# A change to a kernel

A Trainium2 kernel in raw Bass. Each change is traced through the code before it is run; then its result is given, and at the end why.

## The inputs

From the reference program:

~~~python
kernel_name = 'mk_audio_tower_d1_tok_audfeat1024_r4_80f5b6'
~~~

The reference program's inputs, by name, type and shape:

~~~text
x: float32 [32, 256, 256]
L0_tok_h0: float32 [8]
L0_attn_W: float32 [768, 256]
L0_attn_b: float32 [768]
L0_ffn_w1: float32 [1024, 256]
L0_ffn_conv_w: float32 [1024, 1, 3]
L0_ffn_conv_b: float32 [1024]
L0_ffn_w2: float32 [256, 1024]
~~~

## The kernel

This version passes the check below. Parts that the changes do not touch are left out, as marked.

~~~python
from contextlib import ExitStack
import concourse.bass as bass
from concourse import mybir
F32 = mybir.dt.float32
BF16 = mybir.dt.bfloat16
ALU = mybir.AluOpType
ACT = mybir.ActivationFunctionType
AX_X = mybir.AxisListType.X
P = 128
B, N, C = 32, 256, 256
L1, T = 131, 69
TAPS = 8
NH, HS = 16, 16
F = 1024
CK, FK = C // P, F // P
GB = 4
NG = B // GB
W = GB * T
HB = 4
VW = 32
PARTS = ((0, 0), (0, 1), (0, 2), (1, 0), (1, 1), (2, 0))
KS = len(PARTS) * HS
KM = KS + 3
MAGIC = 12582912.0
EPS = 1e-5
XR = 2 * GB
RES = 4
def build(nc, x, h0, attn_wT, bqk, bv, w1T, w2T, conv_w, conv_b, taps_at, ident, mask_q, mask_k, out):
    with ExitStack() as ctx:
        def sb(name, shape, dt=F32):
            return ctx.enter_context(nc.sbuf_tensor(name, shape, dt))
        def sem(name):
            return ctx.enter_context(nc.semaphore(name))
        h0_b = sb("h0_b", [P, TAPS])
        at_sb = sb("at_sb", [P, 2 * (N + T)])
        filt = sb("filt", [P, 2 * (N + T)])
        TT = sb("TT", [P, 2, T])
        wT = sb("wT", [P, CK, 3 * C])
        bqk_sb = sb("bqk_sb", [P, 4])
        bqk_sc = sb("bqk_sc", [P, 4])
# ... lines 41 to 45 left out
        cw = sb("cw", [P, FK, 3])
# ... lines 47 to 52 left out
        ones = sb("ones", [P, P])
# ... lines 54 to 64 left out
        xT = sb("xT", [P, CK, W])
        qkf = sb("qkf", [P, 4, W])
# ... lines 67 to 93 left out
        dg = sb("dg", [T, GB, T])
        rb = sb("rb", [P, W])
        hid = sb("hid", [P, RES, GB, T])
        rt = sb("rt", [P, RES, GB, T])
# ... lines 98 to 109 left out
        pair = [ctx.enter_context(nc.psum_tensor(f"pair{i}", [P, 2, 512], F32)) for i in range(4)]
        bank = [pair[i // 2][:, i % 2] for i in range(8)]
        parts_dram = nc.dram_tensor("parts_dram", (2, 3, 4, P, W), BF16, kind="Internal").ap()
        max_dram = nc.dram_tensor("max_dram", (2, 3, NH * GB, T), BF16, kind="Internal").ap()
# ... lines 114 to 143 left out
        qk_pe = sem("qk_pe")
        qk_f = sem("qk_f")
# ... lines 146 to 152 left out
        v_done = sem("v_done")
# ... lines 154 to 163 left out
        oT_done = sem("oT_done")
        o_pe = sem("o_pe")
        o_rinv = sem("o_rinv")
        o_att = sem("o_att")
# ... lines 168 to 178 left out
        xqT_done = sem("xqT_done")
        dg_done = sem("dg_done")
        rb_pe = sem("rb_pe")
        rb_done = sem("rb_done")
        f1_pe = sem("f1_pe")
        hid_done = sem("hid_done")
        cv_mid = sem("cv_mid")
        rt_done = sem("rt_done")
        cv_left = sem("cv_left")
        cv_right = sem("cv_right")
        sl_done = sem("sl_done")
        table = sem("table")
        amx_done = sem("amx_done")
        amxT_pe = sem("amxT_pe")
        f_scale = sem("f_scale")
        s2_pe = sem("s2_pe")
        u_done = sem("u_done")
        hq_done = sem("hq_done")
        f2_pe = sem("f2_pe")
        res_done = sem("res_done")
        out_saved = sem("out_saved")
        x_in = [sem(f"x_in{i}") for i in range(XR)]
        def wait(eng, name, value):
            if not isinstance(value, int) or value > 0:
                eng.wait_ge(name, value)
        def steps(eng, step):
            for s in range(3):
                step(s, s % 2)
            with eng.Fori(0, (NG - 4) // 2) as r:
                step(2 * r + 3, 1, True)
                step(2 * r + 4, 0, True)
            for s in range(NG - 1, NG + 2):
                step(s, s % 2)
        def has(s, mid):
            return (True, True, True) if mid else (s < NG, 1 <= s <= NG, s >= 2)
        block = ctx.enter_context(nc.Block())
        @block.sync
        def _(sp):
            def load_x(g, par):
                for j in range(GB):
                    k = GB * par + j
                    sp.dma_start(xin[:, k], x[GB * g + j].rearrange("(p c) d -> p c d", c=2)).then_inc(x_in[k], 16)
# ... lines 221 to 223 left out
            sp.dma_start(idf[:], ident).then_inc(c_ident, 16)
            sp.dma_start(wT[:], attn_wT.rearrange("(c p) n -> p c n", p=P)).then_inc(c_attn, 16)
            sp.dma_start(bqk_sb[:], bqk).then_inc(c_attn, 16)
            sp.dma_start(bv_b[:], bv[None, :].broadcast_to((T, C))).then_inc(c_attn, 16)
# ... lines 228 to 230 left out
            sp.dma_start(w1_raw[:], w1T.rearrange("(c p) n -> p c n", p=P)).then_inc(c_w1, 16)
            sp.dma_start(cw[:], conv_w).then_inc(c_w1, 16)
            sp.dma_start(cb[:], conv_b).then_inc(c_w1, 16)
            sp.dma_start(w2_raw[:], w2T.rearrange("(c p) n -> p c n", p=P)).then_inc(c_w2, 16)
# ... lines 235 to 265 left out
        def _(pe):
# ... lines 267 to 276 left out
            def keep_clock(bk, n):
                for _ in range(n):
                    pe.matmul(bk[:, 0:P], ones[:], ones[:], start=True, stop=True, skip_group_check=True)
            def tokens(g, par, j):
                pe.wait_ge(x_in[GB * par + j], 8 * (g - par) + 16)
                if j == 0:
                    wait(pe, v_done, GB * g)
                    wait(pe, o_att, GB * (g - 1))
                if j == 1:
                    wait(pe, qk_f, 4 * g)
                    wait(pe, oT_done, GB * (g - 1))
                if j >= 2:
                    wait(pe, y_kept, GB * g + j - 1)
                for c in range(2):
                    mm = pe.matmul(bank[j % 2][0:T, 0:C], TT[:, c], xin[:, GB * par + j, c], start=c == 0, stop=c == 1)
                mm.then_inc(y_pe, 1)
            def turn_xn(g, h):
                wait(pe, xn_done, GB * g + 2 * h + 2)
                wait(pe, y_kept, GB * (g + 1))
                for jj in range(2):
                    for c in range(CK):
                        at = (jj * CK + c) * T
                        mm = pe.transpose(bank[h][:, at:at + T], xn[:, 2 * h + jj, c * P:(c + 1) * P], idf[0:T, 0:T])
                mm.then_inc(xT_pe, 1)
            def scores_t(g, par, j):
                for u in range(2):
                    wait(pe, p_done, 8 * g + 2 * j + u - 1)
                    if j == 0 and u == 0:
                        wait(pe, s_max, 8 * (g + 1))
                        wait(pe, mT_done, g + 1)
                        wait(pe, m_rows, 16 * (g + 1))
                    score_unit(g, par, j, u, k6, q6, P, mk, st_pe)
            def score_unit(g, par, j, u, left, right, rows, mask, done):
                for hb in range(2):
                    bk = pair[1 + u][:, hb]
                    pe.matmul(bk[0:T, 0:HB * T], idm[:], mask[:], start=True, stop=False, skip_group_check=True)
                    for i in range(HB):
                        h = 8 * u + HB * hb + i
                        mm = pe.matmul(bk[0:T, i * T:(i + 1) * T], left[0:rows, par, h, j * T:(j + 1) * T],
                                       right[0:rows, par, h, j * T:(j + 1) * T], start=False, stop=i == HB - 1,
                                       skip_group_check=True)
                mm.then_inc(done, 1)
            def values(g, par, j, qk_so_far):
                wait(pe, p_done, 8 * g + 2 * j + 2)
                wait(pe, oT_done, GB * g + j)
                wait(pe, qk_f, qk_so_far)
                for h in range(NH):
                    q = h % 4
                    mm = pe.matmul(bank[1][VW * q:VW * (q + 1), (h // 4) * T:(h // 4 + 1) * T], v[:, par, j, h],
                                   pT[:, j % 2, h], start=True, stop=True, tile_position=(0, VW * q))
                mm.then_inc(oT_pe, 1)
            def turn_o(g, j, v_so_far):
                wait(pe, oT_done, GB * g + j + 1)
                wait(pe, o_att, GB * g + j)
                wait(pe, v_done, v_so_far)
                for i in range(NH // 4):
                    mm = pe.transpose(bank[0][0:T, i * P:(i + 1) * P], oT[:, i], idf[:])
                mm.then_inc(o_pe, 1)
            def turn_xq(g):
                wait(pe, xq_done, g + 1)
                wait(pe, res_done, GB * g)
                bk = bank[6].bitcast(BF16)
                for j in range(GB):
                    for c in range(CK):
                        at = (j * CK + c) * (T + 1)
                        mm = pe.transpose(bk[:, at:at + T], xq[:, j, c * P:(c + 1) * P], idb[0:T, 0:T])
                mm.then_inc(xqT_pe, 1)
            def spread_rb(g):
                wait(pe, dg_done, g + 1)
                pe.matmul(bank[7][:, 0:W], ones[0:T, :], dg[:].rearrange("p b t -> p (b t)"),
                          start=True, stop=True).then_inc(rb_pe, 1)
            def project(g, m):
                if m == 0:
                    wait(pe, xT_done, 2 * g + 2)
                if m > 0:
                    wait(pe, qk_f, 4 * g + m)
                for c in range(CK):
                    mm = pe.matmul(bank[1][:, 0:W], wT[:, c, m * P:(m + 1) * P], xT[:, c], start=c == 0, stop=c == 1)
                mm.then_inc(qk_pe, 1)
                if m > 0:
                    wait(pe, v_done, GB * g + m)
                for c in range(CK):
                    mm = pe.matmul(bank[0][0:T, 0:C], xT[:, c, m * T:(m + 1) * T], wT[:, c, 2 * C:3 * C],
                                   start=c == 0, stop=c == 1)
                mm.then_inc(v_pe, 1)
            def scores(g, par, j, u):
                wait(pe, s_max, 8 * g + 2 * j + u - 1)
                if j == 0 and u == 0:
                    wait(pe, q_stacked, 16 * 2 * len(PARTS) * (g + 1))
                    wait(pe, p_done, 8 * g)
                score_unit(g, par, j, u, q6, k6, KS, mq, s_pe)
            def turn_m(g):
                wait(pe, m_parts, 4 * (g + 1))
                wait(pe, s_max, 8 * (g + 1))
                pe.sem_inc(passed, 1)
                bk = bank[4].bitcast(BF16)
                for i in range(3):
                    mm = pe.transpose(bk[0:NH * GB, i * (T + 1):i * (T + 1) + T], mp[:, i], idb[0:T, 0:T])
                mm.then_inc(mT_pe, 1)
            def hidden(g, m):
                if m == 0:
                    wait(pe, xqT_done, g + 1)
                if m == 1:
                    wait(pe, rb_done, g + 1)
                if m >= 2:
                    wait(pe, hid_done, FK * g + m - 1)
                for c in range(CK):
                    mm = pe.matmul(bank[6 + m % 2][:, 0:W], w1q[:, c, m * P:(m + 1) * P], xqT[:, c], start=c == 0, stop=c == 1)
                mm.then_inc(f1_pe, 1)
            def turn_amx(g):
                wait(pe, amx_done, g + 1)
                wait(pe, hid_done, FK * (g + 1))
                for j in range(GB):
                    mm = pe.transpose(bank[6][0:T, j * P:(j + 1) * P], amx[:, j * T:(j + 1) * T], idf[:])
                mm.then_inc(amxT_pe, 1)
            def spread_s2(g):
                wait(pe, f_scale, 5 * (g + 1))
                pe.matmul(bank[7][:, 0:W], ones[0:T, :], dg2[:].rearrange("p b t -> p (b t)"),
                          start=True, stop=True).then_inc(s2_pe, 1)
            def down(g, j):
                if j == 0 or j == 2:
                    wait(pe, hq_done, 2 * g + j // 2 + 1)
                if j == 1:
                    wait(pe, hq_done, 2 * g + 2)
                if j >= 2:
                    wait(pe, res_done, GB * g + j - 1)
                for m in range(FK):
                    mm = pe.matmul(bank[6 + j % 2][0:T, 0:C], hq[:, m, j * T:(j + 1) * T], w2q[:, m], start=m == 0, stop=m == FK - 1)
                mm.then_inc(f2_pe, 1)
            def step(s, par, mid=False):
                front, attend, ffn = has(s, mid)
                a, d, e = s, s - 1, s - 2
                if front:
                    for j in range(GB):
                        tokens(a, par, j)
                if attend:
                    for n in range(3):
                        scores(d, 1 - par, n // 2, n % 2)
                if not mid and s == 0:
                    wait(pe, c_attn, 80)
                if ffn:
                    wait(pe, res_done, GB * e)
                    keep_clock(bank[7], W1)
                if front:
                    turn_xn(a, 0)
                    turn_xn(a, 1)
                for n in range(3, 5):
                    if attend:
                        scores(d, 1 - par, n // 2, n % 2)
                    if front:
                        project(a, n - 3)
                if ffn:
                    turn_xq(e)
                    spread_rb(e)
                if not mid and s == 2:
                    wait(pe, c_w1q, 3)
                for m in range(FK):
                    if ffn:
                        hidden(e, m)
                    if attend and m < 3:
                        scores(d, 1 - par, (m + 5) // 2, (m + 5) % 2)
                    if front and m < 2:
                        project(a, m + 2)
                    if attend and m == 4:
                        turn_m(d)
                if not mid and s == 1:
                    wait(pe, c_wabs, 2)
                    pe.matmul(bank[6][:, 0:2], ones[:], wsum[:], start=True, stop=True).then_inc(c_wsum, 1)
                if not mid and s == 2:
                    wait(pe, c_w2q, 3)
                if attend:
                    wait(pe, s_max, 8 * (d + 1))
                    keep_clock(bank[2], W2)
                    scores_t(d, 1 - par, 0)
                    wait(pe, qk_f, 4 * (a + 1) if front else 4 * NG)
                    keep_clock(bank[1], W3)
                if ffn:
                    turn_amx(e)
                for j in range(1, GB + 2):
                    if attend and j < GB:
                        scores_t(d, 1 - par, j)
                    if attend and 1 <= j <= GB:
                        values(d, 1 - par, j - 1, 4 * (a + 1) if front else 4 * NG)
                    if ffn and j == 1:
                        spread_s2(e)
                    if attend and j >= 2:
                        turn_o(d, j - 2, GB * (a + 1) if front else GB * NG)
                    if ffn and j >= 4:
                        down(e, j - 4)
                for j in range(2, GB):
                    if ffn:
                        down(e, j)
            steps(pe, step)
        @block.scalar
        def _(act):
            wait(act, c_TT_pe, 2)
            for c in range(2):
                act.copy(TT[:, c], bank[2 + c][:, 0:T]).then_inc(c_TT, 1)
            def keep_y(a, ap_, j):
                wait(act, y_pe, GB * a + j + 1)
                if j == 0:
                    wait(act, h1_done, GB * (a - 1))
                act.copy(y[:, ap_, j], bank[j % 2][0:T, 0:C]).then_inc(y_kept, 1)
            def keep_xT(a, h):
                wait(act, xT_pe, 2 * a + h + 1)
                if h == 0:
                    wait(act, v_pe, GB * a)
                src = bank[h][:, 0:2 * CK * T].rearrange("p (b c t) -> p c b t", c=CK, t=T)
                dst = xT[:, :, 2 * h * T:2 * (h + 1) * T].rearrange("p c (b t) -> p c b t", t=T)
                act.copy(dst, src).then_inc(xT_done, 1)
            def keep_xq(e):
                wait(act, xqT_pe, e + 1)
                wait(act, f1_pe, FK * e)
                src = bank[6].bitcast(BF16)[:, 0:GB * CK * (T + 1)].rearrange("p (b c t) -> p c b t", c=CK, t=T + 1)[:, :, :, 0:T]
                for c in range(CK):
                    ins = act.copy(xqT[:, c].rearrange("p (b t) -> p b t", t=T), src[:, c])
                ins.then_inc(xqT_done, 1)
                wait(act, rb_pe, e + 1)
                wait(act, hid_done, FK * e)
                act.copy(rb[:], bank[7][:, 0:W]).then_inc(rb_done, 1)
            def conv(e, m):
                wait(act, hid_done, FK * e + m + 1)
                if m == 0:
                    wait(act, hq_done, 2 * e)
                    wait(act, cv_right, FK * e)
                if m >= RES:
                    wait(act, cv_right, FK * e + m - RES + 1)
                k = m % RES
                h_in = hid[:, k].rearrange("p b t -> p (b t)")
                act.activation(sl[:, m], h_in, ACT.Identity, bias=cb[:, m:m + 1],
                               scale=cw[:, m, 1:2]).then_inc(cv_mid, 1)
                act.activation(rt[:, k].rearrange("p b t -> p (b t)"), h_in, ACT.Copy, scale=cw[:, m, 2:3]).then_inc(rt_done, 1)
            def silu_table(e):
                wait(act, table, e)
                act.activation(unused[:], idf[0:1, 0:1], ACT.Silu).then_inc(table, 1)
            def silu(e, half_):
                wait(act, cv_right, FK * e + FK // 2 * (half_ + 1))
                cs = slice(FK // 2 * half_, FK // 2 * (half_ + 1))
                act.activation(sl[:, cs], sl[:, cs], ACT.Silu).then_inc(sl_done, 1)
            def keep_m(d):
                wait(act, mT_pe, d + 1)
                wait(act, m_saved, 16 * d)
                act.copy(mT[:], bank[4].bitcast(BF16)[0:NH * GB, 0:3 * (T + 1)].rearrange("p (i t) -> p i t", t=T + 1)[:, :, 0:T]).then_inc(mT_done, 1)
            def keep_qkv(a, ap_, m):
                wait(act, qk_pe, 4 * a + m + 1)
                if m == 0:
                    wait(act, part_3, a)
                    wait(act, rest_1, a)
                act.activation(qkf[:, m], bank[1][:, 0:W], ACT.Identity, bias=bqk_sc[:, m:m + 1],
                               scale=0.25 if m < 2 else 1.0).then_inc(qk_f, 1)
                wait(act, v_pe, GB * a + m + 1)
                if m == 0:
                    wait(act, oT_pe, GB * (a - 1))
                act.copy(v[0:T, ap_, m, :, 0:HS], bank[0][0:T, 0:C].rearrange("p (h d) -> p h d", d=HS)).then_inc(v_done, 1)
            def exponentials(d, j):
                for u in range(2):
                    wait(act, st_pe, 8 * d + 2 * j + u + 1)
                    if u == 0:
                        wait(act, oT_pe, GB * d + j - 1)
                    act.activation(pT[0:T, j % 2, 8 * u:8 * u + 2 * HB].rearrange("p (k h) t -> p k (h t)", k=2),
                                   pair[1 + u][0:T, :, 0:HB * T], ACT.Exp).then_inc(p_done, 1)
            def keep_o(d, j):
                wait(act, oT_pe, GB * d + j + 1)
                wait(act, o_pe, GB * d + j)
                act.copy(oT[:].rearrange("p a t -> p (a t)"), bank[1][:, 0:W]).then_inc(oT_done, 1)
            def sum_weights():
                scratch = sl[:].rearrange("p a t -> p (a t)")[:, 0:CK * F]
                wait(act, c_w1, 48)
                act.activation(scratch, w1_raw[:].rearrange("p c n -> p (c n)"), ACT.Abs, accum_out=wsum[:, 0:1]).then_inc(c_wabs, 1)
                wait(act, c_w2, 16)
                wait(act, c_wabs, 1)
                act.activation(scratch, w2_raw[:].rearrange("p c n -> p (c n)"), ACT.Abs, accum_out=wsum[:, 1:2]).then_inc(c_wabs, 1)
            def step(s, par, mid=False):
# ... lines 550 to 556 left out
                        wait(act, c_zero, 3)
                if ffn:
                    silu_table(e)
                if front:
                    keep_xT(a, 0)
                    keep_xT(a, 1)
                    keep_qkv(a, par, 0)
                    keep_qkv(a, par, 1)
                if ffn:
                    keep_xq(e)
                for m in range(FK):
                    if ffn:
                        conv(e, m)
                    if front and m < 2:
                        keep_qkv(a, par, m + 2)
                    if attend and m == 4:
                        keep_m(d)
                    if ffn and m == FK // 2 + 1:
                        silu(e, 0)
                if ffn:
                    silu(e, 1)
                if not mid and s == 0:
# ... lines 579 to 587 left out
        def _(dve):
            wait(dve, c_small, 32)
            for t in range(TAPS):
# ... lines 591 to 594 left out
                if t:
                    ins.then_inc(c_hit, 1)
                    wait(dve, c_hit, t)
                    dve.tensor_tensor(filt[:], filt[:], hit, ALU.add).then_inc(c_filt, 1)
                else:
                    ins.then_inc(c_filt, 1)
            wait(dve, c_ident, 16)
            dve.tensor_copy(idb[:], idf[:]).then_inc(c_idb, 1)
            wait(dve, c_ones, 1)
            dve.tensor_scalar(idm[:], idf[:, 0:T], 1.0, None, ALU.mult).then_inc(c_idb, 1)
            wait(dve, c_attn, 80)
            dve.tensor_copy(mq[:], stage_m[:, 0]).then_inc(c_mask, 1)
            dve.tensor_copy(mk[:], stage_m[:, 1]).then_inc(c_mask, 1)
            dve.tensor_scalar(bqk_sc[:, 0:2], bqk_sb[:, 0:2], 0.25, None, ALU.mult)
            dve.tensor_copy(bqk_sc[:, 2:4], bqk_sb[:, 2:4]).then_inc(c_bq, 1)
            def front_stats(g, par, j):
                wait(dve, y_kept, GB * g + j + 1)
                wait(dve, y_mean, GB * (g - 1) + j + 1)
                dve.bn_stats(y_st[:, j], y[:, par, j]).then_inc(y_stat, 1)
            def front_means(g, h):
                wait(dve, y_stat, GB * g + 2 * h + 2)
                wait(dve, xn_done, GB * g)
                dve.sem_inc(passed, 1)
                for j in range(2 * h, 2 * h + 2):
                    dve.bn_aggr(y_mv[:, j], y_st[:, j]).then_inc(y_mean, 1)
            def front_norm(g, par, h):
                wait(dve, y_rstd, 2 * g + h + 1)
                if h == 0:
                    wait(dve, xT_pe, 2 * g)
                for j in range(2 * h, 2 * h + 2):
                    dve.tensor_scalar(xn[:, j], y[:, par, j], y_mv[:, j, 0:1], y_rs[:, j:j + 1],
                                      ALU.subtract, ALU.mult).then_inc(xn_done, 1)
            def attend_out(g, par, j):
                wait(dve, o_pe, GB * g + j + 1)
                o = bank[0][0:T, :].rearrange("p (h w) -> p h w", w=VW)
                wait(dve, o_att, GB * g + j)
                dve.reciprocal(rinv[:], o[:, :, HS]).then_inc(o_rinv, 1)
                wait(dve, o_rinv, GB * g + j + 1)
                wait(dve, h1_done, GB * (g - 1) + j + 1)
                dve.tensor_tensor(att[:, j].rearrange("p (h d) -> p h d", d=HS), o[:, :, 0:HS],
                                  rinv[:].unsqueeze(2).broadcast_to((T, NH, HS)), ALU.mult).then_inc(o_att, 1)
            def attend_stats(g, par, j):
                wait(dve, h1_done, GB * g + j + 1)
                wait(dve, h_mean, GB * (g - 1) + j + 1)
                dve.bn_stats(h_st[:, j], h1[:, par, j]).then_inc(h_stat, 1)
            def attend_means(g):
                wait(dve, h_stat, GB * (g + 1))
                wait(dve, x2_done, GB * g)
                dve.sem_inc(passed, 1)
                for j in range(GB):
                    dve.bn_aggr(h_mv[:, j], h_st[:, j]).then_inc(h_mean, 1)
            def attend_norm(g, par):
                wait(dve, h_rstd, g + 1)
                wait(dve, xs_done, GB * g)
                for j in range(GB):
                    dve.tensor_scalar(x2[:, j], h1[:, par, j], h_mv[:, j, 0:1], h_rs[:, j:j + 1],
                                      ALU.subtract, ALU.mult).then_inc(x2_done, 1)
            def largest(g):
                wait(dve, x2_done, GB * (g + 1))
                wait(dve, a_scale, 4 * g)
                dve.tensor_reduce(am[:], x2[:], AX_X, ALU.max, apply_absolute_value=True).then_inc(x2_max, 1)
            def scales(g):
                wait(dve, x2_max, g + 1)
                dve.tensor_scalar(amc[:], am[:], EPS, None, ALU.max).then_inc(a_scale, 1)
                wait(dve, a_scale, 4 * g + 1)
                dve.reciprocal(ars[:], amc[:]).then_inc(a_scale, 1)
                dve.tensor_scalar(arw[:], amc[:], 1.0 / 127.0, wmean[0:T, 0:1], ALU.mult, ALU.mult).then_inc(a_scale, 1)
                wait(dve, a_scale, 4 * g + 2)
                wait(dve, xs_done, GB * g)
                dve.tensor_scalar(asc[:], ars[:], 127.0, None, ALU.mult).then_inc(a_scale, 1)
                wait(dve, a_scale, 4 * g + 3)
                wait(dve, rb_pe, g)
                dve.tensor_tensor(dg[:], idf[0:T, 0:T].unsqueeze(1).broadcast_to((T, GB, T)),
                                  arw[:].unsqueeze(2).broadcast_to((T, GB, T)), ALU.mult).then_inc(dg_done, 1)
            def attend_round(g):
                wait(dve, xs_done, GB * (g + 1))
                wait(dve, xqT_pe, g)
                dve.tensor_scalar(xq[:], xs[:], MAGIC, None, ALU.subtract).then_inc(xq_done, 1)
            def split_1(g):
                wait(dve, qk_f, 4 * (g + 1))
                wait(dve, parts_saved, 48 * g)
                dve.tensor_copy(part[0][:], qkf[:]).then_inc(part_1, 1)
            def split_2(g):
                wait(dve, rest_1, g + 1)
                wait(dve, parts_saved, 48 * g)
                dve.tensor_copy(part[1][:], qkr[:]).then_inc(part_2, 1)
            def maxima(g, j, u):
                wait(dve, s_pe, 8 * g + 2 * j + u + 1)
                if j == 0 and u == 0:
                    wait(dve, m_parts, 4 * g)
                dve.tensor_reduce(mx[:, 8 * u:8 * u + 2 * HB, j].rearrange("p (k h) -> p k h", k=2),
                                  pair[1 + u][0:T, :, 0:HB * T].rearrange("p k (h t) -> p k h t", t=T),
                                  AX_X, ALU.max).then_inc(s_max, 1)
            def max_parts(g):
                m = mx[:].rearrange("p h b -> p (h b)")
                r = mxr[:].rearrange("p h b -> p (h b)")
                wait(dve, s_max, 8 * (g + 1))
                wait(dve, mT_pe, g)
                dve.tensor_scalar(mp[:, 0], m, -1.0, None, ALU.mult).then_inc(m_parts, 1)
                wait(dve, m_parts, 4 * g + 1)
                dve.scalar_tensor_tensor(out=r, in0=m, scalar=-1.0, in1=mp[:, 0], op0=ALU.mult, op1=ALU.subtract).then_inc(m_parts, 1)
                wait(dve, m_parts, 4 * g + 2)
                dve.tensor_copy(mp[:, 1], r).then_inc(m_parts, 1)
                wait(dve, m_parts, 4 * g + 3)
                dve.tensor_tensor(mp[:, 2], r, mp[:, 1], ALU.subtract).then_inc(m_parts, 1)
            def dequant(g, m):
                k = m % RES
                wait(dve, f1_pe, FK * g + m + 1)
                if m == 0:
                    wait(dve, rb_done, g + 1)
                    wait(dve, cv_right, FK * g)
                if m >= RES:
                    wait(dve, cv_right, FK * g + m - RES + 1)
                dve.tensor_tensor(hid[:, k].rearrange("p b t -> p (b t)"), bank[6 + m % 2][:, 0:W], rb[:], ALU.mult).then_inc(hid_done, 1)
            def left_tap(g, m):
                k = m % RES
                wait(dve, cv_mid, FK * g + m + 1)
                c = sl[:, m].rearrange("p (b t) -> p b t", t=T)
                dve.scalar_tensor_tensor(out=c[:, :, 1:T], in0=hid[:, k, :, 0:T - 1], scalar=cw[:, m, 0:1],
                                         in1=c[:, :, 1:T], op0=ALU.mult, op1=ALU.add).then_inc(cv_left, 1)
            def chunk_max(g):
                wait(dve, sl_done, 2 * (g + 1))
                wait(dve, amxT_pe, g)
                dve.tensor_reduce(amx[:], sl[:].rearrange("p m t -> p t m"), AX_X, ALU.max, apply_absolute_value=True).then_inc(amx_done, 1)
            def ffn_scale(g):
                wait(dve, amxT_pe, g + 1)
                wait(dve, f_scale, 5 * g)
                dve.tensor_reduce(a2[:], bank[6][0:T, 0:GB * P].rearrange("p (b n) -> p b n", n=P), AX_X, ALU.max).then_inc(f_scale, 1)
                wait(dve, f_scale, 5 * g + 1)
                dve.tensor_scalar(a2c[:], a2[:], EPS, None, ALU.max).then_inc(f_scale, 1)
                wait(dve, f_scale, 5 * g + 2)
                dve.reciprocal(a2r[:], a2c[:]).then_inc(f_scale, 1)
                wait(dve, res_done, GB * g)
                dve.tensor_scalar(a2w[:], a2c[:], 1.0 / 127.0, wmean[0:T, 1:2], ALU.mult, ALU.mult).then_inc(f_scale, 1)
                wait(dve, f_scale, 5 * g + 3)
                wait(dve, s2_pe, g)
                dve.scalar_tensor_tensor(out=dg2[:], in0=idf[0:T, 0:T].unsqueeze(1).broadcast_to((T, GB, T)), scalar=127.0,
                                         in1=a2r[:].unsqueeze(2).broadcast_to((T, GB, T)), op0=ALU.mult,
                                         op1=ALU.mult).then_inc(f_scale, 1)
            def ffn_round(g, h):
                two = slice(2 * h * T, 2 * (h + 1) * T)
                if h == 0:
                    wait(dve, s2_pe, g + 1)
                    wait(dve, amx_done, g + 1)
                    wait(dve, f2_pe, GB * g)
                dve.tensor_tensor(sl[:, :, two], sl[:, :, two], bank[7][:, two].unsqueeze(1).broadcast_to((P, FK, 2 * T)),
                                  ALU.mult).then_inc(u_done, 1)
                wait(dve, u_done, 2 * g + h + 1)
                dve.tensor_scalar(hq[:, :, two], sl[:, :, two], MAGIC, MAGIC, ALU.add, ALU.subtract).then_inc(hq_done, 1)
            def result(g, par, j):
                wait(dve, f2_pe, GB * g + j + 1)
                if j == 0:
                    wait(dve, f_scale, 5 * (g + 1))
                    wait(dve, out_saved, 16 * g)
                dve.scalar_tensor_tensor(out=res[:, j], in0=bank[6 + j % 2][0:T, 0:C], scalar=a2w[:, j:j + 1],
                                         in1=h1[:, par, j], op0=ALU.mult, op1=ALU.add).then_inc(res_done, 1)
            def quant_weights():
                wait(dve, c_wsum, 1)
                dve.tensor_scalar(wmean[:], bank[6][:, 0:2], 1.0 / (C * F), EPS, ALU.mult, ALU.max).then_inc(c_wmean, 1)
                wait(dve, c_wmean, 1)
                dve.reciprocal(wscale[:], wmean[:]).then_inc(c_wmean, 1)
                wait(dve, c_wmean, 2)
                for i, (raw, q, done) in enumerate(((w1_raw, w1q, c_w1q), (w2_raw, w2q, c_w2q))):
                    dve.tensor_scalar(raw[:], raw[:], wscale[:, i:i + 1], MAGIC, ALU.mult, ALU.add).then_inc(done, 1)
                    wait(dve, done, 1)
                    dve.tensor_scalar(raw[:], raw[:], MAGIC, 1.0, ALU.subtract, ALU.min).then_inc(done, 1)
                    wait(dve, done, 2)
                    dve.tensor_scalar(q[:], raw[:], -1.0, None, ALU.max).then_inc(done, 1)
            def step(s, par, mid=False):
# ... lines 764 to 778 left out
                if ffn:
                    largest(e)
                if attend:
                    maxima(d, 0, 1)
                if front:
                    front_norm(a, par, 0)
                if ffn:
                    scales(e)
                if front:
                    front_norm(a, par, 1)
                for n in range(2, 5):
                    if attend:
                        maxima(d, n // 2, n % 2)
                    if ffn and n == 3:
                        attend_round(e)
                for m in range(FK + 1):
                    if ffn and m < FK:
                        dequant(e, m)
                    if attend and m < 3:
                        maxima(d, (m + 5) // 2, (m + 5) % 2)
                    if attend and m == 3:
                        max_parts(d)
                    if front and m == 5:
                        split_1(a)
                    if ffn and m >= 1:
                        left_tap(e, m - 1)
                if ffn:
                    chunk_max(e)
                    ffn_scale(e)
                if front:
                    split_2(a)
                if attend:
                    attend_out(d, 1 - par, 0)
# ... lines 812 to 834 left out
        def _(pool):
            pool.memset(ones[:], 1.0).then_inc(c_ones, 1)
            pool.memset(half[:], -0.5)
            pool.memset(v[:], 0.0).then_inc(c_zero, 1)
            wait(pool, c_zero, 1)
            pool.memset(v[0:T, 0, :, :, HS:HS + 1], 1.0).then_inc(c_zero, 1)
            pool.memset(v[0:T, 1, :, :, HS:HS + 1], 1.0).then_inc(c_zero, 1)
            pool.memset(pT[:].rearrange("p k h t -> p (k h t)"), 0.0).then_inc(c_zero, 1)
            wait(pool, c_zero, 4)
# ... lines 844 to 848 left out
            def front_rstd(g, h):
                wait(pool, y_mean, GB * g + 2 * h + 2)
                pool.sem_inc(passed, 1)
                two = slice(2 * h, 2 * h + 2)
                pool.tensor_scalar(y_ve[:, two], y_mv[:, two, 1], EPS, None, ALU.add).then_inc(y_var, 1)
                wait(pool, y_var, 2 * g + h + 1)
                pool.tensor_tensor(y_rs[:, two], y_ve[:, two], half[:, two], ALU.pow).then_inc(y_rstd, 1)
            def add_bias(g, par):
                if isinstance(g, int) and g == 0:
                    wait(pool, c_attn, 80)
                wait(pool, xn_done, GB * (g + 1))
                pool.tensor_tensor(y[:, par], y[:, par], bv_b[:].unsqueeze(1).broadcast_to((T, GB, C)), ALU.add).then_inc(y_bias, 1)
            def residual(g, par, j):
                wait(pool, o_att, GB * g + j + 1)
                if j == 0:
                    wait(pool, y_bias, g + 1)
                    wait(pool, res_done, GB * (g - 1))
                pool.tensor_tensor(h1[:, par, j], att[:, j], y[:, par, j], ALU.add).then_inc(h1_done, 1)
            def attend_rstd(g):
                wait(pool, h_mean, GB * (g + 1))
                pool.sem_inc(passed, 1)
                pool.tensor_scalar(h_ve[:], h_mv[:, :, 1], EPS, None, ALU.add).then_inc(h_var, 1)
                wait(pool, h_var, g + 1)
                pool.tensor_tensor(h_rs[:], h_ve[:], half[:], ALU.pow).then_inc(h_rstd, 1)
            def attend_scale(g):
                wait(pool, a_scale, 4 * g + 4)
                wait(pool, xq_done, g)
                pool.sem_inc(passed, 1)
                for j in range(GB):
                    pool.tensor_scalar(xs[:, j], x2[:, j], asc[:, j:j + 1], MAGIC, ALU.mult, ALU.add).then_inc(xs_done, 1)
            def split_rest_1(g):
                wait(pool, part_1, g + 1)
                wait(pool, part_2, g)
                wait(pool, part_3, g)
                pool.tensor_tensor(qkr[:], qkf[:], part[0][:], ALU.subtract).then_inc(rest_1, 1)
            def split_3(g):
                wait(pool, part_2, g + 1)
                wait(pool, parts_saved, 48 * g)
                pool.tensor_tensor(part[2][:], qkr[:], part[1][:], ALU.subtract).then_inc(part_3, 1)
            def right_tap(g, m):
                k = m % RES
                wait(pool, rt_done, FK * g + m + 1)
                wait(pool, cv_left, FK * g + m + 1)
                c = sl[:, m].rearrange("p (b t) -> p b t", t=T)
                pool.tensor_tensor(c[:, :, 0:T - 1], c[:, :, 0:T - 1], rt[:, k, :, 1:T], ALU.add).then_inc(cv_right, 1)
            def step(s, par, mid=False):
                front, attend, ffn = has(s, mid)
                a, d, e = s, s - 1, s - 2
# ... lines 897 to 899 left out
                if ffn:
                    attend_scale(e)
                if front:
                    add_bias(a, par)
                if ffn:
                    for m in range(FK):
                        right_tap(e, m)
                if front:
                    split_rest_1(a)
                if front:
                    split_3(a)
                if attend:
                    for j in range(GB):
# ... lines 913 to 915 left out
_INS = ["x", "h0", "attn_wT", "bqk", "bv", "w1T", "w2T", "conv_w", "conv_b", "taps_at", "ident", "mask_q", "mask_k"]
# ... lines 917 to 922 left out
    both = np.concatenate([level1, level2], 1)
# ... lines 924 to 931 left out
    return at, np.eye(P, dtype=np.float32), mask[0], mask[1]
def kernel(x, L0_tok_h0, L0_attn_W, L0_attn_b, L0_ffn_w1, L0_ffn_conv_w, L0_ffn_conv_b, L0_ffn_w2):
# ... lines 934 to 952 left out
    args = [nc.dram_tensor(n, a.shape, mybir.dt.from_np(a.dtype), kind="ExternalInput").ap() for n, a in arrays.items()]
    out = nc.dram_tensor("out", (B, T, C), F32, kind="ExternalOutput").ap()
# ... lines 955 to 958 left out
~~~

## The check

Each version is built for the chip and then run in the instruction-level simulator with its race detector on. The run must end, and the outputs must be finite and agree with the reference within bounds. A version can fail by a data race, a semaphore race, a deadlock, NaN or inf, wrong values, a read of memory that it has not written, or a refusal by the build. The simulator fills memory that was never written with NaN and refuses most reads of bytes that still belong to an earlier tile.

## Change 1, to the kernel above

~~~diff
--- before.py
+++ after.py
@@ -15,6 +15,8 @@
 CK, FK = C // P, F // P
 GB = 4
 NG = B // GB
+QK_BANK = (1, 7, 1, 1)
+V_BANK = (0, 6, 0, 0)
 W = GB * T
 HB = 4
 VW = 32
@@ -25,6 +27,10 @@
 EPS = 1e-5
 XR = 2 * GB
 RES = 4
+BY_VECTOR = (3, 7)
+def right_taps(g, m):
+    mine = sum(c <= m for c in BY_VECTOR)
+    return (FK - len(BY_VECTOR)) * g + m + 1 - mine, len(BY_VECTOR) * g + mine
 def build(nc, x, h0, attn_wT, bqk, bv, w1T, w2T, conv_w, conv_b, taps_at, ident, mask_q, mask_k, out):
     with ExitStack() as ctx:
         def sb(name, shape, dt=F32):
@@ -186,6 +192,7 @@
         rt_done = sem("rt_done")
         cv_left = sem("cv_left")
         cv_right = sem("cv_right")
+        cv_right_v = sem("cv_right_v")
         sl_done = sem("sl_done")
         table = sem("table")
         amx_done = sem("amx_done")
@@ -332,31 +339,39 @@
                 for i in range(NH // 4):
                     mm = pe.transpose(bank[0][0:T, i * P:(i + 1) * P], oT[:, i], idf[:])
                 mm.then_inc(o_pe, 1)
-            def turn_xq(g):
+            def turn_xq(g, v_so_far, o_so_far):
                 wait(pe, xq_done, g + 1)
-                wait(pe, res_done, GB * g)
-                bk = bank[6].bitcast(BF16)
+                wait(pe, v_done, v_so_far)
+                wait(pe, o_att, o_so_far)
+                bk = bank[0].bitcast(BF16)
                 for j in range(GB):
                     for c in range(CK):
                         at = (j * CK + c) * (T + 1)
                         mm = pe.transpose(bk[:, at:at + T], xq[:, j, c * P:(c + 1) * P], idb[0:T, 0:T])
                 mm.then_inc(xqT_pe, 1)
-            def spread_rb(g):
+            def spread_rb(g, qk_so_far, oT_so_far):
+                wait(pe, qk_f, qk_so_far)
+                wait(pe, oT_done, oT_so_far)
                 wait(pe, dg_done, g + 1)
-                pe.matmul(bank[7][:, 0:W], ones[0:T, :], dg[:].rearrange("p b t -> p (b t)"),
+                pe.matmul(bank[1][:, 0:W], ones[0:T, :], dg[:].rearrange("p b t -> p (b t)"),
                           start=True, stop=True).then_inc(rb_pe, 1)
-            def project(g, m):
+            def project_qk(g, m):
                 if m == 0:
                     wait(pe, xT_done, 2 * g + 2)
-                if m > 0:
+                if m == 2:
+                    wait(pe, rb_done, g - 1)
+                if m == 3:
                     wait(pe, qk_f, 4 * g + m)
                 for c in range(CK):
-                    mm = pe.matmul(bank[1][:, 0:W], wT[:, c, m * P:(m + 1) * P], xT[:, c], start=c == 0, stop=c == 1)
+                    mm = pe.matmul(bank[QK_BANK[m]][:, 0:W], wT[:, c, m * P:(m + 1) * P], xT[:, c], start=c == 0, stop=c == 1)
                 mm.then_inc(qk_pe, 1)
-                if m > 0:
+            def project_v(g, m):
+                if m == 2:
+                    wait(pe, xqT_done, g - 1)
+                if m == 3:
                     wait(pe, v_done, GB * g + m)
                 for c in range(CK):
-                    mm = pe.matmul(bank[0][0:T, 0:C], xT[:, c, m * T:(m + 1) * T], wT[:, c, 2 * C:3 * C],
+                    mm = pe.matmul(bank[V_BANK[m]][0:T, 0:C], xT[:, c, m * T:(m + 1) * T], wT[:, c, 2 * C:3 * C],
                                    start=c == 0, stop=c == 1)
                 mm.then_inc(v_pe, 1)
             def scores(g, par, j, u):
@@ -373,11 +388,12 @@
                 for i in range(3):
                     mm = pe.transpose(bk[0:NH * GB, i * (T + 1):i * (T + 1) + T], mp[:, i], idb[0:T, 0:T])
                 mm.then_inc(mT_pe, 1)
-            def hidden(g, m):
+            def hidden(g, m, qk_so_far, v_so_far):
                 if m == 0:
                     wait(pe, xqT_done, g + 1)
-                if m == 1:
-                    wait(pe, rb_done, g + 1)
+                    wait(pe, v_done, v_so_far)
+                    wait(pe, qk_f, qk_so_far)
+                    wait(pe, res_done, GB * g)
                 if m >= 2:
                     wait(pe, hid_done, FK * g + m - 1)
                 for c in range(CK):
@@ -409,6 +425,8 @@
                 if front:
                     for j in range(GB):
                         tokens(a, par, j)
+                qk_2 = 4 * a + 2 if front else 4 * NG
+                v_2 = GB * a + 2 if front else GB * NG
                 if attend:
                     for n in range(3):
                         scores(d, 1 - par, n // 2, n % 2)
@@ -420,24 +438,29 @@
                 if front:
                     turn_xn(a, 0)
                     turn_xn(a, 1)
-                for n in range(3, 5):
+                for n in range(2):
+                    if front:
+                        project_qk(a, n)
+                        project_v(a, n)
                     if attend:
-                        scores(d, 1 - par, n // 2, n % 2)
-                    if front:
-                        project(a, n - 3)
-                if ffn:
-                    turn_xq(e)
-                    spread_rb(e)
+                        scores(d, 1 - par, (n + 3) // 2, (n + 3) % 2)
+                if attend:
+                    scores(d, 1 - par, 2, 1)
+                if ffn:
+                    spread_rb(e, qk_2 - 1 if front else 4 * NG, GB * e + GB)
+                    turn_xq(e, v_2 - 1 if front else GB * NG, GB * e + GB)
                 if not mid and s == 2:
                     wait(pe, c_w1q, 3)
                 for m in range(FK):
                     if ffn:
-                        hidden(e, m)
-                    if attend and m < 3:
-                        scores(d, 1 - par, (m + 5) // 2, (m + 5) % 2)
-                    if front and m < 2:
-                        project(a, m + 2)
-                    if attend and m == 4:
+                        hidden(e, m, qk_2, v_2)
+                    if attend and m in (1, 2):
+                        scores(d, 1 - par, 3, m - 1)
+                    if front and m in (1, 4):
+                        project_qk(a, 2 + m // 3)
+                    if front and m in (2, 5):
+                        project_v(a, 2 + m // 3)
+                    if attend and m == 5:
                         turn_m(d)
                 if not mid and s == 1:
                     wait(pe, c_wabs, 2)
@@ -455,12 +478,12 @@
                 for j in range(1, GB + 2):
                     if attend and j < GB:
                         scores_t(d, 1 - par, j)
+                    if attend and j >= 2:
+                        turn_o(d, j - 2, GB * (a + 1) if front else GB * NG)
                     if attend and 1 <= j <= GB:
                         values(d, 1 - par, j - 1, 4 * (a + 1) if front else 4 * NG)
                     if ffn and j == 1:
                         spread_s2(e)
-                    if attend and j >= 2:
-                        turn_o(d, j - 2, GB * (a + 1) if front else GB * NG)
                     if ffn and j >= 4:
                         down(e, j - 4)
                 for j in range(2, GB):
@@ -485,49 +508,52 @@
                 dst = xT[:, :, 2 * h * T:2 * (h + 1) * T].rearrange("p c (b t) -> p c b t", t=T)
                 act.copy(dst, src).then_inc(xT_done, 1)
             def keep_xq(e):
+                wait(act, rb_pe, e + 1)
+                wait(act, hid_done, FK * e)
+                act.copy(rb[:], bank[1][:, 0:W]).then_inc(rb_done, 1)
                 wait(act, xqT_pe, e + 1)
                 wait(act, f1_pe, FK * e)
-                src = bank[6].bitcast(BF16)[:, 0:GB * CK * (T + 1)].rearrange("p (b c t) -> p c b t", c=CK, t=T + 1)[:, :, :, 0:T]
+                src = bank[0].bitcast(BF16)[:, 0:GB * CK * (T + 1)].rearrange("p (b c t) -> p c b t", c=CK, t=T + 1)[:, :, :, 0:T]
                 for c in range(CK):
                     ins = act.copy(xqT[:, c].rearrange("p (b t) -> p b t", t=T), src[:, c])
                 ins.then_inc(xqT_done, 1)
-                wait(act, rb_pe, e + 1)
-                wait(act, hid_done, FK * e)
-                act.copy(rb[:], bank[7][:, 0:W]).then_inc(rb_done, 1)
             def conv(e, m):
                 wait(act, hid_done, FK * e + m + 1)
                 if m == 0:
                     wait(act, hq_done, 2 * e)
-                    wait(act, cv_right, FK * e)
+                    wait(act, cv_right, right_taps(e, -1)[0])
                 if m >= RES:
-                    wait(act, cv_right, FK * e + m - RES + 1)
+                    wait(act, cv_right, right_taps(e, m - RES)[0])
                 k = m % RES
                 h_in = hid[:, k].rearrange("p b t -> p (b t)")
                 act.activation(sl[:, m], h_in, ACT.Identity, bias=cb[:, m:m + 1],
                                scale=cw[:, m, 1:2]).then_inc(cv_mid, 1)
-                act.activation(rt[:, k].rearrange("p b t -> p (b t)"), h_in, ACT.Copy, scale=cw[:, m, 2:3]).then_inc(rt_done, 1)
+                if m not in BY_VECTOR:
+                    act.activation(rt[:, k].rearrange("p b t -> p (b t)"), h_in, ACT.Copy, scale=cw[:, m, 2:3]).then_inc(rt_done, 1)
             def silu_table(e):
                 wait(act, table, e)
                 act.activation(unused[:], idf[0:1, 0:1], ACT.Silu).then_inc(table, 1)
             def silu(e, half_):
-                wait(act, cv_right, FK * e + FK // 2 * (half_ + 1))
+                wait(act, cv_right, right_taps(e, FK // 2 * (half_ + 1) - 1)[0])
+                wait(act, cv_right_v, right_taps(e, FK // 2 * (half_ + 1) - 1)[1])
                 cs = slice(FK // 2 * half_, FK // 2 * (half_ + 1))
                 act.activation(sl[:, cs], sl[:, cs], ACT.Silu).then_inc(sl_done, 1)
             def keep_m(d):
                 wait(act, mT_pe, d + 1)
                 wait(act, m_saved, 16 * d)
                 act.copy(mT[:], bank[4].bitcast(BF16)[0:NH * GB, 0:3 * (T + 1)].rearrange("p (i t) -> p i t", t=T + 1)[:, :, 0:T]).then_inc(mT_done, 1)
-            def keep_qkv(a, ap_, m):
+            def keep_qk(a, m):
                 wait(act, qk_pe, 4 * a + m + 1)
                 if m == 0:
                     wait(act, part_3, a)
                     wait(act, rest_1, a)
-                act.activation(qkf[:, m], bank[1][:, 0:W], ACT.Identity, bias=bqk_sc[:, m:m + 1],
+                act.activation(qkf[:, m], bank[QK_BANK[m]][:, 0:W], ACT.Identity, bias=bqk_sc[:, m:m + 1],
                                scale=0.25 if m < 2 else 1.0).then_inc(qk_f, 1)
+            def keep_v(a, ap_, m):
                 wait(act, v_pe, GB * a + m + 1)
                 if m == 0:
                     wait(act, oT_pe, GB * (a - 1))
-                act.copy(v[0:T, ap_, m, :, 0:HS], bank[0][0:T, 0:C].rearrange("p (h d) -> p h d", d=HS)).then_inc(v_done, 1)
+                act.copy(v[0:T, ap_, m, :, 0:HS], bank[V_BANK[m]][0:T, 0:C].rearrange("p (h d) -> p h d", d=HS)).then_inc(v_done, 1)
             def exponentials(d, j):
                 for u in range(2):
                     wait(act, st_pe, 8 * d + 2 * j + u + 1)
@@ -560,16 +586,19 @@
                 if front:
                     keep_xT(a, 0)
                     keep_xT(a, 1)
-                    keep_qkv(a, par, 0)
-                    keep_qkv(a, par, 1)
+                    for m in range(2):
+                        keep_qk(a, m)
+                        keep_v(a, par, m)
                 if ffn:
                     keep_xq(e)
                 for m in range(FK):
                     if ffn:
                         conv(e, m)
-                    if front and m < 2:
-                        keep_qkv(a, par, m + 2)
-                    if attend and m == 4:
+                    if front and m in (1, 4):
+                        keep_qk(a, 2 + m // 3)
+                    if front and m in (2, 5):
+                        keep_v(a, par, 2 + m // 3)
+                    if attend and m == 5:
                         keep_m(d)
                     if ffn and m == FK // 2 + 1:
                         silu(e, 0)
@@ -702,9 +731,9 @@
                 wait(dve, f1_pe, FK * g + m + 1)
                 if m == 0:
                     wait(dve, rb_done, g + 1)
-                    wait(dve, cv_right, FK * g)
+                    wait(dve, cv_right, right_taps(g, -1)[0])
                 if m >= RES:
-                    wait(dve, cv_right, FK * g + m - RES + 1)
+                    wait(dve, cv_right, right_taps(g, m - RES)[0])
                 dve.tensor_tensor(hid[:, k].rearrange("p b t -> p (b t)"), bank[6 + m % 2][:, 0:W], rb[:], ALU.mult).then_inc(hid_done, 1)
             def left_tap(g, m):
                 k = m % RES
@@ -712,6 +741,10 @@
                 c = sl[:, m].rearrange("p (b t) -> p b t", t=T)
                 dve.scalar_tensor_tensor(out=c[:, :, 1:T], in0=hid[:, k, :, 0:T - 1], scalar=cw[:, m, 0:1],
                                          in1=c[:, :, 1:T], op0=ALU.mult, op1=ALU.add).then_inc(cv_left, 1)
+                if m in BY_VECTOR:
+                    wait(dve, cv_left, FK * g + m + 1)
+                    dve.scalar_tensor_tensor(out=c[:, :, 0:T - 1], in0=hid[:, k, :, 1:T], scalar=cw[:, m, 2:3],
+                                             in1=c[:, :, 0:T - 1], op0=ALU.mult, op1=ALU.add).then_inc(cv_right_v, 1)
             def chunk_max(g):
                 wait(dve, sl_done, 2 * (g + 1))
                 wait(dve, amxT_pe, g)
@@ -786,7 +819,7 @@
                     scales(e)
                 if front:
                     front_norm(a, par, 1)
-                for n in range(2, 5):
+                for n in range(2, 6):
                     if attend:
                         maxima(d, n // 2, n % 2)
                     if ffn and n == 3:
@@ -794,14 +827,14 @@
                 for m in range(FK + 1):
                     if ffn and m < FK:
                         dequant(e, m)
-                    if attend and m < 3:
-                        maxima(d, (m + 5) // 2, (m + 5) % 2)
-                    if attend and m == 3:
+                    if attend and m in (2, 3):
+                        maxima(d, 3, m - 2)
+                    if attend and m == 4:
                         max_parts(d)
-                    if front and m == 5:
-                        split_1(a)
                     if ffn and m >= 1:
                         left_tap(e, m - 1)
+                    if front and m == 7:
+                        split_1(a)
                 if ffn:
                     chunk_max(e)
                     ffn_scale(e)
@@ -887,7 +920,7 @@
                 pool.tensor_tensor(part[2][:], qkr[:], part[1][:], ALU.subtract).then_inc(part_3, 1)
             def right_tap(g, m):
                 k = m % RES
-                wait(pool, rt_done, FK * g + m + 1)
+                wait(pool, rt_done, right_taps(g, m)[0])
                 wait(pool, cv_left, FK * g + m + 1)
                 c = sl[:, m].rearrange("p (b t) -> p b t", t=T)
                 pool.tensor_tensor(c[:, :, 0:T - 1], c[:, :, 0:T - 1], rt[:, k, :, 1:T], ALU.add).then_inc(cv_right, 1)
@@ -903,7 +936,8 @@
                     add_bias(a, par)
                 if ffn:
                     for m in range(FK):
-                        right_tap(e, m)
+                        if m not in BY_VECTOR:
+                            right_tap(e, m)
                 if front:
                     split_rest_1(a)
                 if front:
~~~

### Trace

1. Hunks in order.
- Constants: QK_BANK=(1,7,1,1), V_BANK=(0,6,0,0), BY_VECTOR=(3,7), function right_taps; new semaphore cv_right_v.
- PE turn_xq moves from bank 6 to bank 0; spread_rb moves from bank 7 to bank 1, both with new waits on v_done/o_att and qk_f/oT_done.
- PE project splits into project_qk and project_v. Part 1 goes to banks 7 and 6, and the waits change.
- hidden: rb_done wait dropped; v_done, qk_f and res_done waits added at m=0.
- PE step: projection, score and turn_m places move; spread_rb precedes turn_xq; turn_o precedes values.
- ACT: keep_xq reads rb from bank 1 and then xq from bank 0; conv skips rt for m=3,7; silu waits on two semaphores; keep_qkv splits.
- DVE: dequant waits use right_taps; left_tap gains a right-tap instruction for m=3,7; maxima, max_parts and split_1 move.
- Pool: right_tap counts change and m=3,7 are skipped.

2. right_taps counts, FK=8. m=-1 gives (6g, 2g); m=0 gives 6g+1; m=2 gives 6g+3; m=3 gives (6g+3, 2g+1); m=7 gives (6g+6, 2g+2). Pool raises cv_right for m=0,1,2,4,5,6, six times per group. rt_done also rises six times, so `wait(pool, rt_done, right_taps(g, m)[0])` matches. The counts hold.

3. Does the vector right tap have its inputs ordered? It reads sl[:, m], written by the left tap just before; `wait(dve, cv_left, FK * g + m + 1)` covers that. hid[:, 3] came from dequant, and conv's cv_mid wait follows hid_done. The operands hid, cw and c are in SBUF, legal for DVE. silu(e,0) waits cv_right 6e+3 and cv_right_v 2e+1; silu(e,1) waits 6e+6 and 2e+2. dequant(7) rewrites hid slot 3; ACT's read of it in conv(3) was awaited through cv_mid in left_tap(3), and the other reader is DVE itself, in left_tap(3): dequant(7) waits f1_pe 8g+8, and hidden(7) had waited hid_done 8g+6, raised by dequant(5), which comes after left_tap(3). Closed.

4. Bank 0 and 1 for a middle trip, say s=4: a=4, e=2. spread_rb waits qk_f for qk_2-1 = 17, so keep_qk(4,0) has read bank 1, and oT_done 12, so keep_o of group 2 has read it. turn_xq waits v_done 17 and o_att 12. Then project_qk(4,2) waits rb_done 3, which is e+1, so ACT's rb copy has finished. project_v(4,2) waits xqT_done 3. The middle trip is ordered.

5. Banks 6 and 7 for the same trip: project_qk(4,1) on bank 7 follows `wait(pe, res_done, GB * e)` in the step, covering the previous down reads. hidden(2,0) waits v_done 18 and qk_f 18, so keep_v(4,1) and keep_qk(4,1) have finished. That also closes.

6. At s=2, project_v(2,1) writes bank 6 before the c_w1q wait. Could DVE still be reading the weight sums in bank 6? quant_weights reads bank 6 into wmean, and scales(0) at s=2 needs wmean before front_norm(2,1). turn_xn(2,1) waits xn_done 12. quant_weights is called in a part left out, but wmean's first use places it before that, and it waits c_wmean 1 itself. No fault rests on this place.

7. The first trip, s=0: front=True, attend=False, ffn=False, a=0. On PE after tokens: wait c_attn 80, turn_xn(0,0), turn_xn(0,1). Then n=0: project_qk(0,0) waits xT_done 2, writes bank 1 columns 0:276, qk_pe=1. project_v(0,0) writes bank 0. n=1: project_qk(0,1) writes bank 7 with no wait; project_v(0,1) writes bank 6 with no wait. spread_rb, turn_xq and hidden are all skipped because ffn is False. Scores are skipped too.

8. At m=1 of the FK loop, `if front and m in (1, 4): project_qk(a, 2 + m // 3)` runs project_qk(0,2). Its wait is `wait(pe, rb_done, g - 1)`, value -1. The helper emits a wait only for `value > 0`, so none is emitted. QK_BANK[2] is 1, so it writes bank 1, 128 partitions, columns 0:276.

9. Who reads bank 1 then? ACT keep_qk(0,0): `act.activation(qkf[:, m], bank[QK_BANK[m]][:, 0:W], ...)`, after qk_pe 1, raising qk_f to 1. The removed code was `if m > 0: wait(pe, qk_f, 4 * g + m)`, which ordered this. In the new code qk_f is first awaited by PE at m=3, with value 3, after project_qk(0,2). Does another wait between step 7's project_qk(0,0) and project_qk(0,2) imply qk_f 1? There is none: the only waits between are the ones guarded by ffn, attend or s == 2. Nothing orders ACT's read before PE's overwrite.

10. Bank 0 likewise: project_v(0,2) at m=2 has `wait(pe, xqT_done, g - 1)`, value -1, no wait. keep_v(0,0) reads bank 0 after v_pe 1. No v_done wait exists between. A second unordered pair.

11. At s=1, a=1: values rb_done 0 and xqT_done 0 also vanish, since ffn is still False. Between project_qk(1,0) and project_qk(1,2) PE waits only in scores for group 0 (s_max, and earlier q_stacked). s_max comes from DVE maxima of old scores, and does not follow qk_f of group 1. The same fault repeats.

12. The Trainium skill's PSUM page says ACT and PE touching one bank and quadrant at once raises PSUM_COLLISION, and that hardware does not arbitrate. PE's queue running ahead of ACT is only limited by semaphores, so a faster PE order is no protection.

13. Remaining places. DVE maxima n=2..5, then (3,0) and (3,1) at m=2,3, follow PE's scores order. max_parts at m=4 comes after s_max 8(g+1), and turn_m sits after hidden(5), which needs only hid_done 4; no cycle. split_1 at m=7 needs qk_f 4(g+1): ACT's keep_qk(3) follows conv(4), which needs only cv_right 6e+1. For j=2, turn_o(d,0) waits oT_done 4d+1, the same count values(d,1) waits; no cycle. The last trips, s=8 and 9, have front False, and use 4*NG and GB*NG, reachable totals.

14. Weighing: the steady loop is ordered, while the first two steps lose their bank 1 and bank 0 guards, because rb_done and xqT_done stand in for qk_f and v_done only when an FFN stage runs. The earliest fault is project_qk(0,2) against keep_qk(0,0) on bank 1, unordered on every schedule. Wrong values would be only a consequence. The race detector is forecast to report a PSUM data race.

Verdict before the run: it fails with a data race (chance of passing: 4 in 100).

### Result

The version failed with a data race.

~~~text
PsumBankConflict: PSUM bank conflict (core 0): Activation READ(pair0) and the earlier PE WRITE(pair0) both use PSUM bank 1, partitions 0-31, and nothing orders them: the earlier instruction is PE instruction #30 and engine Activation is only synchronized with PE instructions through #22.
Prior Instruction I-405 :  PE Matmult out=[dt.float32@pair0_set+512:[[1024, 128], [1, 276]]] in=[dt.float32@xT_set+276:[[552, 128], [1, 276]], dt.float32@wT_set+1024:[[1536, 128], [1, 128]]] start_tensor_calc=False stop_tensor_calc=True tile_size=(128, 128) tile_position=(0, 0)  update:S[qk_pe]++1
Current Instruction I-3263 : ACT Activation wait:S[qk_pe]>=1 out=[dt.float32@qkf_set:[[1104, 128], [1, 276]]] in=[dt.float32@pair0_set+512:[[1024, 128], [1, 276]], dt.float32@bqk_sc_set:[[4, 128], [1, 1]], 0.25, 0] func=ActivationFunctionType.Identity  update:S[qk_f]++1
~~~

## Trying a fix

Step 9 found this, with step 10 for bank 0: `wT_set+1024` marks PE #30 as `project_qk(0, 2)`, writing bank 1; Activation, waiting for qk_pe>=1, is ordered only through PE #22. Each part-2 projection needs its own bank's part-0 copy awaited as well.

~~~diff
--- before.py
+++ after.py
@@ -360,4 +360,5 @@
                     wait(pe, xT_done, 2 * g + 2)
                 if m == 2:
+                    wait(pe, qk_f, 4 * g + 1)
                     wait(pe, rb_done, g - 1)
                 if m == 3:
@@ -368,4 +369,5 @@
             def project_v(g, m):
                 if m == 2:
+                    wait(pe, v_done, GB * g + 1)
                     wait(pe, xqT_done, g - 1)
                 if m == 3:
~~~

Count 4g+1 of qk_f ends `keep_qk(g, 0)`, and 4g+1 of v_done ends `keep_v(g, 0)`, in every step including the first two. ACT reaches both before `keep_xq`, so no cycle arises, and later increments come from the same ACT queue. The kept rb_done and xqT_done waits still guard the FFN copies. The remaining risk is a hidden fault around banks 6 and 7 or in left-out lines; the printed orders appear closed. Chance of passing: 86 in 100.

The patched version passed the check.

The pass confirms the patch as a whole; it was not run on a chip. It cures the fault and keeps the second banks, giving up only the unsafe overlap in groups 0 and 1. "Each part-2 projection needs" is too wide: from group 2 on, `spread_rb` and `turn_xq` have already made PE wait for 4g+1. The `v_done` line was not run alone, so it is not proven separately.

## Why change 1 failed

The rule comes from the code's helper: a wait for zero or less is not emitted, so it orders nothing. A bank's next fill must be ordered, on every trip, after the reads of what it overwrites, by its own wait or by an earlier one that already covers them. The old kernel had this in `if m > 0:` with `wait(pe, qk_f, 4 * g + m)`, and the same for `v_done`.

A chip is exposed too: by the Trainium skill's PSUM page, a TensorE write meeting a ScalarE read in one bank and quadrant raises `PSUM_COLLISION`.

The trace in hindsight. Steps 8 and 9 decided it, and they hold.

Step 13 is false in "conv(4), which needs only cv_right 6e+1": `conv` also waits `hid_done` 8e+5.

Step 6 rested on left-out lines for where `quant_weights` is called.

The bank 0 pair of step 10 and the repeat at s=1 in step 11 follow from the code, but the message names neither. The patched version has neither, since its `qk_f` and `v_done` waits for 4g+1 cover groups 0 and 1. The pass also fits the orderings of steps 3 to 5, in the simulator only.

To carry over. When a change replaces a bank's reader wait with the semaphore of a stage that starts some steps later, evaluate that wait for the first groups: where its value is zero or less it is not emitted, and the remaining waits must order the reuse of the bank.
